# A change to a kernel

A Trainium2 kernel in raw Bass. Each change is traced through the code before it is run; then its result is given, and at the end why.

## The inputs

From the reference program:

~~~python
kernel_name = 'mk_seq_preln_d1_jaxref_r8_e7e0e7'
~~~

The reference program's inputs, by name, type and shape:

~~~text
L0_attn_x: float32 [8, 512, 128]
L0_attn_Wq: float32 [128, 1024]
L0_attn_bq: float32 [1024]
L0_attn_Wkv: float32 [128, 2048]
L0_attn_bkv: float32 [2048]
L0_attn_Wo: float32 [1024, 128]
L0_attn_bo: float32 [128]
L0_ffn_w1s: float32 [128, 512]
L0_ffn_w2s: float32 [128, 512]
L0_ffn_w3s: float32 [512, 128]
L0_ffn_W1: float32 [8, 128, 512]
L0_ffn_W2: float32 [8, 128, 512]
L0_ffn_W3: float32 [8, 512, 128]
L0_ffn_Wg: float32 [128, 8]
~~~

## The kernel

This version passes the check below. Parts that the changes do not touch are left out, as marked.

~~~python
from contextlib import ExitStack
import concourse.bass as bass
from concourse import mybir
F32 = mybir.dt.float32
F32R = mybir.dt.float32r
BF16 = mybir.dt.bfloat16
F16 = mybir.dt.float16
U32 = mybir.dt.uint32
I32 = mybir.dt.int32
ALU = mybir.AluOpType
ACT = mybir.ActivationFunctionType
AX_X = mybir.AxisListType.X
P = 128
BATCH, SEQ, EMB = 8, 512, 128
HEADS, DHEAD = 16, 64
HALF = DHEAD // 2
GROUP = P // HALF
GROUPS = HEADS // GROUP
QT = SEQ // P
UNITS = [[(0, 0), (1, 0), (1, 1)], [(2, k) for k in range(3)], [(3, k) for k in range(4)]]
NU = len(UNITS)
STEPS = GROUP * NU
BSTEPS = GROUPS * STEPS
GW = GROUP * DHEAD
TILES = BATCH * QT
EPS = 1e-5
EXPERTS, INTER = 8, 512
TOKENS = BATCH * SEQ
ROW = EMB + 1
NOBODY = TOKENS
RTILES = TILES + EXPERTS - 1
SLOTS = RTILES * P
CHUNK = INTER // P
RING = 8
AHEAD = 2
NEG = -1e30
# ... lines 37 to 49 stand in the diff
CHUNKS_PER_BATCH = sum(len(chunks_of(i)) for i in range(GROUPS))
assert CHUNKS_PER_BATCH % 2 == 0
def chunk_at(b, hg, kind, last=False):
    n = chunks_before(hg, kind, last)
    return FIRST_CHUNKS + CHUNKS_PER_BATCH * b + n, (FIRST_CHUNKS + n) % 2
def first_chunk(m):
    return m, m % 2
def end_chunk(i):
    m, bank = chunk_at(BATCH - 1, GROUPS - 1, WO, True)
    return m + 1 + i, (bank + 1 + i) % 2
def attention(nc, ctx, x, wqk, wv, wo, bqk, bv, bo, tables, x_res, xn2, logits, xt2_all, zeros_to, consts):
    def sb(name, shape, dt):
        return ctx.enter_context(nc.sbuf_tensor(name, shape, dt))
# ... lines 63 to 69 stand in the diff
    wv_lo = sb("wv_lo", [P, NG, GW], F16)
    wo_hi = sb("wo_hi", [P, 2 * NG, EMB], F16)
    wo_lo = sb("wo_lo", [P, 2 * NG, EMB], F16)
    wo_raw = xn2[:, :, :].rearrange("p t r -> p (t r)")[:, 0:2 * NG * EMB].rearrange("p (g m) -> p g m", m=EMB)
    rope = sb("rope", [P, 2, 2, 2, SEQ], F32)
    bqk_s = sb("bqk_s", [P, NG, 4], F32)
    bv_s = sb("bv_s", [P, 2 * NG], F32)
    bo_s = sb("bo_s", [P, 1], F32)
    ident = consts["ident"]
    ident_b = sb("ident_b", [P, P], BF16)
    causal = sb("causal", [P, P], BF16)
    zero_row = sb("zero_row", [P, ROW], F32)
    bias_col = sb("bias_col", [P, 1], F32)
    acc = sb("acc", [P, SEQ], F32)
    stats = sb("stats", [P, QT, 6], F32)
    mv = sb("mv", [P, QT, 2], F32)
    veps = sb("veps", [P, QT], F32)
    mhalf = sb("mhalf", [P, QT], F32)
    wait_pad = sb("wait_pad", [P, 1], F32)
    rstd = sb("rstd", [P, QT], F32)
    xn = sb("xn", [P, QT, EMB], F32)
    stats2 = sb("stats2", [P, QT, 6], F32)
    mv2 = sb("mv2", [P, QT, 2], F32)
    veps2 = sb("veps2", [P, QT], F32)
    rstd2 = sb("rstd2", [P, QT], F32)
    xn2_t = sb("xn2_t", [P, QT, EMB], F32)
    xt2 = sb("xt2", [P, SEQ], F32)
    wg_s = sb("wg_s", [P, EXPERTS], F32)
    xt_hi = sb("xt_hi", [P, 2, SEQ], F16)
    xt_lo = sb("xt_lo", [P, 2, SEQ], F16)
    k_half = sb("k_half", [P, 2, SEQ], F32)
# ... lines 101 to 109 stand in the diff
    up = sb("up", [P, 2], I32)
    down = sb("down", [P, 2], I32)
    rope_down = sb("rope_down", [P, 1], F32)
    o_up = sb("o_up", [P, 1], F32)
    o_down = sb("o_down", [P, 1], F32)
    w_up, wo_up = (up[:, i:i + 1].bitcast(F32) for i in range(2))
    w_down, wo_down = (down[:, i:i + 1].bitcast(F32) for i in range(2))
    w_pieces = ((wqk_hi, wqk_lo, 0, 1), (wv_hi, wv_lo, 0, 1), (wqk_hi, wqk_lo, 1, 2), (wqk_hi, wqk_lo, 2, NG), (wv_hi, wv_lo, 1, NG))
    def w_piece(k):
        hi, lo, g0, g1 = w_pieces[k]
        first, wide = (0, 4 * P) if hi is wqk_hi else (NG * 4 * P, GW)
        flat = (lambda t: t[:, g0:g1, :, :].rearrange("p g k m -> p (g k m)")) if hi is wqk_hi else (
            lambda t: t[:, g0:g1, :].rearrange("p g m -> p (g m)"))
        return flat(hi), flat(lo), w_raw[:, first + g0 * wide:first + g1 * wide]
    probs = [sb(f"probs{u}", [P, len(UNITS[u]) * P], F32) for u in range(NU)]
    pt_hi = [sb(f"pt_hi{u}", [P, len(UNITS[u]), P], F16) for u in range(NU)]
    pt_lo = [sb(f"pt_lo{u}", [P, len(UNITS[u]), P], F16) for u in range(NU)]
    negmax = sb("negmax", [P, 2, QT, GROUP], F32)
    rowsum = sb("rowsum", [P, 2, QT, GROUP], F32)
    recip = sb("recip", [P, QT, GROUP], F32)
    o_sb = sb("o_sb", [P, QT, GW], F32)
    ot_hi = sb("ot_hi", [P, 2, QT, P], F16)
    ot_lo = sb("ot_lo", [P, 2, QT, P], F16)
    with ExitStack() as pctx:
        ps_s = pctx.enter_context(nc.psum_tensor("ps_s", [P, 2, 512], F32))
        ps_pt = pctx.enter_context(nc.psum_tensor("ps_pt", [P, 2, 512], F32))
        ps_o = pctx.enter_context(nc.psum_tensor("ps_o", [P, 2, 2, GW], F32))
        ps_m = pctx.enter_context(nc.psum_tensor("ps_m", [P, 2, 512], F32))
        in_qkv = sem("in_qkv")
        in_rope = sem("in_rope")
        in_w = sem("in_w")
        in_next = sem("in_next")
# ... lines 142 to 146 left out
        wsplit = sem("wsplit")
# ... lines 148 to 151 left out
        chunk = sem("chunk")
# ... lines 153 to 162 left out
        qmul = sem("qmul")
        qad = sem("qad")
        qam = sem("qam")
        radd = sem("radd")
        rhi = sem("rhi")
        rlo = sem("rlo")
        stacked = [sem(f"stacked{h}") for h in range(GROUP)]
        wsum = sem("wsum")
# ... lines 171 to 190 left out
        otd = sem("otd")
# ... lines 192 to 195 left out
        resd = sem("resd")
        block = pctx.enter_context(nc.Block())
        def tiles_of(u):
            blocks = UNITS[u]
            return [(i, slice(P * min(n for n, b in enumerate(blocks) if b[0] == i),
                              P * (1 + max(n for n, b in enumerate(blocks) if b[0] == i))))
                    for i in sorted({b[0] for b in blocks})]
        def place(j):
            return j % NU, (j % STEPS) // NU, (j // STEPS) % 2
        @block.sync
        def _(sp):
            xr = x.rearrange("b (t p) e -> p (b t) e", p=P)
            sp.dma_start(x_res[:, QT:2 * QT, :], xr[:, 0:QT, :]).then_inc(in_x0, 16)
            sp.dma_start(w_raw[:, 0:4 * NG * P], wqk).then_inc(in_qkv, 16)
            sp.dma_start(w_raw[:, 4 * NG * P:4 * NG * P + NG * GW], wv).then_inc(in_qkv, 16)
            sp.dma_start(ident[:, :], tables["ident"]).then_inc(in_qkv, 16)
            sp.dma_start(bqk_s[:, :, :], bqk).then_inc(in_qkv, 16)
            sp.dma_start(rope[:, :, :, :, :], tables["rope"]).then_inc(in_rope, 16)
            for dst, src in ((wo_raw.rearrange("p g m -> p (g m)"), wo), (bv_s[:, :], bv),
                             (bo_s[:, :], bo.rearrange("(e o) -> e o", o=1)), (ident_b[:, :], tables["ident_b"]),
                             (causal[:, :], tables["causal"]), (wg_s[:, :], tables["wg"])):
                sp.dma_start(dst, src).then_inc(in_w, 16)
            next_consts = [name for name in consts if name != "ident"]
            for name in next_consts:
                sp.dma_start(consts[name][:, :], tables[name]).then_inc(in_next, 16)
            sp.dma_start(x_res[:, 2 * QT:, :], xr[:, QT:, :]).then_inc(in_x, 16)
            def stack_head(G, h):
                used = STEPS * (G - 1) + NU * (h + 1)
                if not isinstance(G, int):
                    used = sp.snap(used)
                if h == 0:
                    sp.wait_ge(rlo, 2 * G + 2)
# ... lines 228 to 234 stand in the diff
                    back = bass.AP(tensor=src.tensor, offset=src.offset + 3 * SEQ,
                                   ap=[list(src.ap[0]), [-SEQ, 3], [1, SEQ]])
                    sp.dma_start(low, back).then_inc(stacked[h], 16)
            def save_xn2(b):
                dst = xn2[:, bass.ds(b * QT, QT), 0:EMB] if isinstance(b, int) else xn2_slot(b)
                x_off = b * (P * SEQ) if isinstance(b, int) else sp.snap(b * (P * SEQ))
                sp.wait_ge(ln2, 13 * b + 13)
                sp.dma_start(dst, xn2_t[:, :, :]).then_inc(xn2_saved, 16)
                x_dst = bass.AP(tensor=xt2_all.tensor, offset=x_off, ap=[[SEQ, P], [1, SEQ]])
                sp.wait_ge(xt2d, b + 1)
                sp.dma_start(x_dst, xt2[:, :]).then_inc(xt2_saved, 16)
            def xn2_slot(b):
                full = xn2[:, 0:QT, 0:EMB]
                return bass.AP(tensor=full.tensor, offset=sp.snap(b * (QT * ROW)), ap=[list(a) for a in full.ap])
            def batch(b, last):
                for hg in range(NG - 1 if last else NG):
                    for h in range(GROUP):
                        stack_head(NG * b + hg + 1, h)
                    if hg == 1:
                        save_xn2(b)
            sp.sem_inc(xn2_saved, 16)
            sp.sem_inc(xt2_saved, 16)
            for h in range(GROUP):
                stack_head(0, h)
            sp.wait_ge(const, 7)
            sp.dma_start(zeros_to, zero_row[:, :].rearrange("p (o r) -> p o r", o=1).broadcast_to([P, SLOTS // P, ROW])).then_inc(filled, 16)
            for b in range(BATCH):
                batch(b, b == BATCH - 1)
            save_xn2(BATCH)
            for sm, v in ((xn2_saved, 16 * (BATCH + 2)), (xt2_saved, 16 * (BATCH + 2)), (filled, 16),
                          (in_next, 16 * len(next_consts))):
                sp.wait_ge(sm, v)
        @block.gpsimd
        def _(pool):
# ... lines 269 to 286 left out
                    nc.gpsimd.tensor_scalar(veps2[:, :], mv2[:, :, 1], EPS, 1.0, ALU.add, ALU.mult).then_inc(ln2, 1)
                pool.wait_ge(ln2, 13 * b + 9)
                nc.gpsimd.tensor_tensor(rstd2[:, :], veps2[:, :], mhalf[:, :], ALU.pow).then_inc(ln2_rstd, 1)
            def normalised(out, slot, mv, rstd, ln, ln_rstd, n):
                pool.wait_ge(ln_rstd, n + 1)
                xs = x_res[:, bass.ds(slot * QT, QT), :]
                by_row = lambda a: a.unsqueeze(2).broadcast_to([P, QT, EMB])
                nc.gpsimd.tensor_tensor(out[:, :, :], xs, by_row(mv[:, :, 0]), ALU.subtract).then_inc(ln, 2)
                pool.wait_ge(ln, 13 * n + 11)
                nc.gpsimd.tensor_tensor(out[:, :, :], out[:, :, :], by_row(rstd[:, :]), ALU.mult).then_inc(ln, 2)
            def norm_rows(n):
                rstd_of(n)
                pool.wait_ge(xt_h, n)
                normalised(xn, n + 1, mv, rstd, ln, ln_rstd, n)
            def norm2_rows(b):
                rstd2_of(b)
                pool.wait_ge(xn2_saved, 16 * b + 16)
                pool.wait_ge(xt2_saved, 16 * b + 16)
                normalised(xn2_t, b, mv2, rstd2, ln2, ln2_rstd, b)
            def k_products(G):
                for ab in range(2):
                    pool.wait_ge(kbd, 2 * G + ab + 1)
                    nc.gpsimd.tensor_tensor(prod[:, 0, ab, :, :], k_half[:, ab:ab + 1, :].broadcast_to([P, 2, SEQ]),
                                            rope[:, 0, ab, :, :], ALU.mult).then_inc(kmul, 1)
            def q_first(G):
                pool.wait_ge(qad, G - 1)
                pool.wait_ge(radd, 2 * G)
                nc.gpsimd.tensor_tensor(prod[:, 1, 0, :, :], qa_half[:, :].unsqueeze(1).broadcast_to([P, 2, SEQ]),
                                        rope[:, 1, 0, :, :], ALU.mult).then_inc(qam, 1)
            def rotate(G, kq):
                if kq:
                    pool.wait_ge(qam, G)
                pool.wait_ge(qmul if kq else kmul, G + 3 if kq else 2 * G + 2)
# ... lines 320 to 345 stand in the diff
                    norm2_rows(norm2)
# ... lines 347 to 354 stand in the diff
                        group_work(NG * b + hg + 1, b + 1 if hg == 0 and not last else None,
                                   b if hg == 1 else None, not (last and hg == NG - 2))
            rstd_of(0)
            pool.wait_ge(roped, 2)
            k_products(0)
            k_products(1)
            rotate(1, 0)
            for b in range(BATCH):
                batch(b, b == BATCH - 1)
            rstd2_of(BATCH)
        @block.scalar
        def _(act):
# ... lines 367 to 373 stand in the diff
            def xt_high(b, at):
                m, bank = at
                act.wait_ge(chunk, m + 1)
                nc.scalar.copy(xt_hi[:, b % 2, :], ps_m[:, bank, :]).then_inc(xt_h, 1)
            def xt2_copy(b, at):
                m, bank = at
                act.wait_ge(chunk, m + 1)
                act.wait_ge(xt2_saved, 16 * b + 16)
# ... lines 382 to 388 stand in the diff
                if not first:
                    act.wait_ge(kmul, 2 * (G - 1) + ab + 1)
                nc.scalar.activation(k_half[:, ab, :], ps_m[:, bank, :], ACT.Identity, bias=bqk_s[:, hg, ab:ab + 1]).then_inc(kbd, 1)
            def q_bias(G, hg, at):
                m, bank = at
                act.wait_ge(chunk, m + 1)
                act.wait_ge(qam, G - 1)
                nc.scalar.activation(qa_half[:, :], ps_m[:, bank, :], ACT.Identity, bias=bqk_s[:, hg, QA:QA + 1]).then_inc(qad, 1)
            def v_first(G, c, par, at, first):
                m, bank = at
                act.wait_ge(chunk, m + 1)
                if not first:
                    act.wait_ge(pvd, STEPS * (G - 1) + 3)
                nc.scalar.activation(v_parts[:, par, 0, 2 * c:2 * c + 2, :].rearrange("p t d -> p (t d)"), ps_m[:, bank, :],
                                     ACT.Copy, scale=V_DOWN).then_inc(v1, 1)
            def exp(n, j):
                u, h, par = place(j)
                act.wait_ge(maxed, n + 1)
                act.wait_ge(turned, n + 1)
                for i, cols in tiles_of(u):
                    last = nc.scalar.activation(probs[u][:, cols], ps_s[:, j % 2, cols], ACT.Exp, bias=negmax[:, par, i, h:h + 1],
                                                accum_out=rowsum[:, par, i, h:h + 1])
                last.then_inc(expd, 1)
            def pt_high(n, j):
                u = j % NU
                act.wait_ge(turned, n + 4)
                act.wait_ge(pvd, n + 1)
                nc.scalar.copy(pt_hi[u][:, :, :].rearrange("p k q -> p (k q)"),
                               ps_pt[:, j % 2, 0:len(UNITS[u]) * P]).then_inc(pthi, 1)
            def ot_copy(c, at):
                m, bank = at
                act.wait_ge(chunk, m + 1)
                nc.scalar.copy(ot_hi[:, :, 2 * c:2 * c + 2, :].rearrange("p f t q -> p f (t q)"),
                               ps_m[:, bank, :].rearrange("p (f q) -> p f q", f=2)).then_inc(otd, 1)
            def batch(b, last):
                for hg in range(NG):
                    tail = last and hg == NG - 1
                    G = NG * b + hg + 1
                    for t in range(STEPS):
                        j = STEPS * hg + t
                        if not (last and j + 2 >= BSTEPS):
                            exp(BSTEPS * b + j + 2, j + 2)
                        if not (last and j + 1 >= BSTEPS):
                            pt_high(BSTEPS * b + j + 1, j + 1)
                        for c in range(2):
                            if t == SLOT_OF[(OT0, OT1)[c]]:
                                ot_copy(c, chunk_at(b, hg, OT0 + c, last))
                        if not tail:
# ... lines 437 to 451 stand in the diff
                w_high(k)
            act.wait_ge(in_rope, 16)
            nc.scalar.activation(rope[:, 0, :, :, :], rope[:, 0, :, :, :], ACT.Copy, scale=rope_down[:, :]).then_inc(roped, 1)
            act.wait_ge(scaled, 2)
            for ab in range(2):
                k_bias(0, ab, 0, first_chunk(1 + ab), True)
            w_high(2)
            for c in range(2):
                v_first(0, c, 0, first_chunk(5 + c), True)
            act.wait_ge(in_w, 96)
            nc.scalar.activation(probs[2][:, :].bitcast(BF16).rearrange("p (g m) -> p g m", m=EMB), wo_raw, ACT.Square,
                                 accum_out=w_sum[:, 1:2]).then_inc(wosum, 1)
            high(0, 0)
            for ab in range(2):
                k_bias(1, ab, 1, first_chunk(8 + ab), False)
            high(0, 1)
            for k in range(3, len(w_pieces)):
                w_high(k)
            act.wait_ge(woscaled, 1)
            nc.scalar.activation(wo_hi[:, :, :], wo_raw, ACT.Copy, scale=wo_up).then_inc(woh, 1)
            exp(0, 0)
            exp(1, 1)
            pt_high(0, 0)
            for b in range(BATCH):
                batch(b, b == BATCH - 1)
            for c in range(2):
                ot_copy(c, end_chunk(c))
            xt2_copy(BATCH, end_chunk(4))
        @block.vector
        def _(dve):
            dve.sem_inc(ptlo, 2)
            dve.sem_inc(normed, 1)
# ... lines 484 to 509 left out
            def xt_low(b, bank):
                dve.wait_ge(xt_h, b + 1)
                nc.vector.tensor_tensor(xt_lo[:, b % 2, :], ps_m[:, bank, :], xt_hi[:, b % 2, :], ALU.subtract).then_inc(xt_l, 1)
            def q_products(G, ab, hg, at, first):
                m, bank = at
                dve.wait_ge(chunk, m + 1)
                if not first:
                    dve.wait_ge(radd, 2 * G)
                nc.vector.scalar_tensor_tensor(
                    out=prod[:, 1, ab, :, :], in0=ps_m[:, bank, :].rearrange("p (o s) -> p o s", o=1).broadcast_to([P, 2, SEQ]),
                    scalar=bqk_s[:, hg, QA + ab:QA + ab + 1], in1=rope[:, 1, ab, :, :],
                    op0=ALU.add, op1=ALU.mult).then_inc(qmul, 1)
            def scales(k, norm, done, ready):
                dve.wait_ge(done, 1)
                n = [expo[:, k, i:i + 1] for i in range(6)]
                steps = ((n[0], norm.bitcast(I32), 23, None, ALU.arith_shift_right, None),
# ... lines 526 to 530 left out
                for i, (out, src, x, y, op, then) in enumerate(steps):
                    if i:
                        dve.wait_ge(ready, min(i, 4))
                    kinds = {} if then is None else {"op1": then}
                    nc.vector.tensor_scalar(out, src, x, y, op, **kinds).then_inc(ready, 1)
# ... lines 536 to 539 left out
            def w_low(k):
                hi, lo, raw = w_piece(k)
                dve.wait_ge(wsplit_hi, k + 1)
                nc.vector.scalar_tensor_tensor(out=lo, in0=raw, scalar=w_up, in1=hi, op0=ALU.mult, op1=ALU.subtract).then_inc(wsplit, 1)
# ... lines 544 to 563 left out
            def normalise(g, c):
                dve.wait_ge(pvd, STEPS * g + (STEPS - NU + 1 if c == 0 else STEPS) + 3)
                nc.vector.tensor_tensor(
                    o_sb[:, 2 * c:2 * c + 2, :].rearrange("p t (h d) -> p (t h) d", d=DHEAD),
                    ps_o[:, c, :, :].rearrange("p t (h d) -> p (t h) d", d=DHEAD),
                    recip[:, 2 * c:2 * c + 2, :].rearrange("p t h -> p (t h)").unsqueeze(2).broadcast_to([P, 2 * GROUP, DHEAD]),
                    ALU.mult).then_inc(normed, 1)
            def ot_low(G, c, at):
                m, bank = at
                dve.wait_ge(otd, 2 * G + c + 1)
                hi = ot_hi[:, :, 2 * c:2 * c + 2, :].rearrange("p f t q -> p f (t q)")
                nc.vector.tensor_tensor(ot_lo[:, :, 2 * c:2 * c + 2, :].rearrange("p f t q -> p f (t q)"),
                                        ps_m[:, bank, :].rearrange("p (f q) -> p f q", f=2), hi, ALU.subtract).then_inc(otl, 1)
            def accumulate(hg, ordinal, at):
                m, bank = at
                dve.wait_ge(chunk, m + 1)
                if hg == 0:
                    nc.vector.tensor_scalar(acc[:, :], ps_m[:, bank, :], bias_col[:, :], None, ALU.add).then_inc(added, 1)
                else:
                    dve.wait_ge(added, ordinal + 1)
                    nc.vector.tensor_tensor(acc[:, :], ps_m[:, bank, :], acc[:, :], ALU.add).then_inc(added, 1)
            def residual(slot, at):
                m, bank = at
                dve.wait_ge(chunk, m + 1)
                xs = x_res[:, bass.ds(slot * QT, QT), :].rearrange("p t e -> p (t e)")
                nc.vector.scalar_tensor_tensor(out=xs, in0=ps_m[:, bank, :], scalar=o_down[:, :], in1=xs, op0=ALU.mult,
                                               op1=ALU.add).then_inc(resd, 1)
            def batch(b, last):
                for hg in range(NG):
                    tail = last and hg == NG - 1
                    g = NG * b + hg
                    for t in range(STEPS):
                        j = STEPS * hg + t
                        if t == STEPS - 1:
                            normalise(g, 0)
                        if not (last and j + 3 >= BSTEPS):
                            rowmax(BSTEPS * b + j + 3, j + 3)
                        if t == 0:
                            normalise(g - 1, 1)
# ... lines 603 to 609 stand in the diff
                                    v_low(g + 1, c, (hg + 1) % 2, chunk_at(b, hg, (V01, V23)[c], last)[1])
                        for c in range(2):
                            if t == SLOT_OF[OT0 + c]:
                                ot_low(g, c, chunk_at(b, hg, OT0 + c, last))
# ... lines 614 to 620 stand in the diff
                            if t == 4:
                                dve.wait_ge(resd, b + 1)
                                nc.vector.memset(wait_pad[:, :], 0.0)
                                ln_stats(b, b, stats2, mv2, ln2)
                        if hg == 2 and t == SLOT_OF[LG]:
# ... lines 626 to 633 stand in the diff
            ln_apply(1, 0, xn, mv, rstd, ln, ln_rstd)
            scales(0, ps_m[:, 1, 0:1], wnorm, scaling)
            nc.vector.tensor_scalar(rope_down[:, :], w_down, 1.0 / X_UP, None, ALU.mult).then_inc(scaled, 1)
            w_low(0)
            xt_low(0, 0)
            bqk_flat = bqk_s[:, :, :].rearrange("p g k -> p (g k)")
            nc.vector.tensor_scalar(bqk_flat, bqk_flat, w_up, X_UP, ALU.mult, ALU.mult).then_inc(scaled, 1)
            w_low(1)
            dve.wait_ge(in_rope, 16)
            dve.wait_ge(scaled, 1)
            rope_q = rope[:, 1, :, :, :].rearrange("p a h s -> p (a h s)")
            nc.vector.tensor_scalar(rope_q, rope_q, rope_down[:, :], None, ALU.mult).then_inc(roped, 1)
            dve.wait_ge(roped, 2)
            for ab in range(2):
                q_products(0, ab, 0, first_chunk(3 + ab), True)
            w_low(2)
            for c in range(2):
                v_low(0, c, 0, first_chunk(5 + c)[1])
            for kq in range(2):
                dve.wait_ge(qmul if kq else kmul, 2)
                nc.vector.tensor_tensor(rot[:, kq, :, :], prod[:, kq, 0, :, :], prod[:, kq, 1, :, :], ALU.add).then_inc(radd, 1)
# ... lines 655 to 661 stand in the diff
                w_low(k)
            scales(1, ps_s[:, 1, 0:1], wonorm, woscaling)
            nc.vector.tensor_scalar(o_up[:, :], w_up, wo_up, X_UP * V_DOWN, ALU.mult, ALU.mult).then_inc(woscaled, 1)
            nc.vector.tensor_scalar(o_down[:, :], w_down, wo_down, 1.0 / (X_UP * V_DOWN), ALU.mult, ALU.mult).then_inc(woscaled, 1)
            dve.wait_ge(woscaled, 2)
            dve.wait_ge(bsum, 1)
            nc.vector.scalar_tensor_tensor(out=bias_col[:, :], in0=ps_s[:, 0, 0:1], scalar=bo_s[:, :], in1=o_up[:, :],
                                           op0=ALU.add, op1=ALU.mult).then_inc(biased, 1)
            dve.wait_ge(woh, 1)
            nc.vector.scalar_tensor_tensor(out=wo_lo[:, :, :], in0=wo_raw, scalar=wo_up, in1=wo_hi[:, :, :],
                                           op0=ALU.mult, op1=ALU.subtract).then_inc(wol, 1)
            for n in range(3):
                rowmax(n, n)
            pt_low(0, 0)
            dve.wait_ge(in_x, 16)
            for b in range(BATCH):
                batch(b, b == BATCH - 1)
            normalise(NG * BATCH - 1, 1)
            for c in range(2):
                ot_low(NG * BATCH, c, end_chunk(c))
            accumulate(NG - 1, NG * BATCH, end_chunk(2))
            residual(BATCH, end_chunk(3))
            dve.wait_ge(resd, BATCH + 1)
            ln_stats(BATCH, BATCH, stats2, mv2, ln2)
            ln_veps(BATCH, mv2, veps2, ln2, 1.0)
            dve.wait_ge(xn2_saved, 16 * BATCH + 16)
            ln_apply(BATCH, BATCH, xn2_t, mv2, rstd2, ln2, ln2_rstd)
            take_logits(BATCH, end_chunk(5))
        @block.tensor
        def _(pe):
            pe.sem_inc(turned, 3)
            pe.sem_inc(pvd, 3)
# ... lines 694 to 697 left out
            def bank_read(kind, g, hg, b, last):
                order = [(i, k) for i in range(NG) for k in chunks_of(i, last)]
                at = order.index((hg, kind))
# ... lines 701 to 706 left out
                if before in (KA, KB):
                    pe.wait_ge(kbd, 2 * (g + 2) + 1 + before - KA)
                elif before == QA:
                    pe.wait_ge(qad, g + 1)
                elif before == QB:
                    pe.wait_ge(qmul, g + 4)
                elif before in (OT0, OT1):
                    pe.wait_ge(otl, 2 * g + 1 + before - OT0)
                elif before in (V01, V23):
                    pe.wait_ge(v2, 2 * (g + 1) + 1 + before - V01)
                elif before == WO:
                    pe.wait_ge(added, g + 2)
                elif before == BACK:
                    pe.wait_ge(resd, b + 1)
                elif before == LNT:
                    pe.wait_ge(xt_l, b + 2)
                elif before == LN2:
                    pe.wait_ge(xt2d, b + 1)
                elif before == LG:
                    pe.wait_ge(lgd, b + 1)
            def project_qk(kind, hg, bank, x):
                split3(ps_m[:, bank, :], wqk_hi[:, hg, kind, :], wqk_lo[:, hg, kind, :], xt_hi[:, x, :], xt_lo[:, x, :]).then_inc(chunk, 1)
            def project_v(c, hg, bank, x):
                for u in range(2):
                    t = 2 * c + u
                    last = split3(ps_m[:, bank, u * GW:(u + 1) * GW], xt_hi[:, x, t * P:(t + 1) * P], xt_lo[:, x, t * P:(t + 1) * P],
                                  wv_hi[:, hg, :], wv_lo[:, hg, :])
                last.then_inc(chunk, 1)
            def project(kind, G, bank):
                hg, x = G % NG, G // NG % 2
                if kind <= QB:
                    project_qk(kind, hg, bank, x)
                else:
                    project_v(0 if kind == V01 else 1, hg, bank, x)
# ... lines 741 to 766 left out
            def scores(n, j, g):
                u, h, _ = place(j)
                if u == 0:
                    pe.wait_ge(stacked[h], 64 * (g + 1))
# ... lines 771 to 788 left out
            def values(n, j, g):
# ... lines 790 to 795 left out
                for blk, (i, k) in enumerate(UNITS[u]):
                    out = ps_o[:, i // 2, i % 2, h * DHEAD:(h + 1) * DHEAD]
                    for pt, parts in ((pt_hi[u], (0, 1)), (pt_lo[u], (0,))):
                        for v in parts:
                            last = nc.tensor.matmul(out, pt[:, blk, :], v_parts[:, par, v, k, h * DHEAD:(h + 1) * DHEAD],
                                                    start=(k == 0 and pt is pt_hi[u] and v == 0),
                                                    stop=(k == i and pt is pt_lo[u]))
                last.then_inc(pvd, 1)
            def issue(kind, g, hg, b, bank):
                if kind in (KA, KB, QA):
                    if hg == 2:
                        pe.wait_ge(xt_l, b + 2)
                    project(kind, g + 2, bank)
                elif kind in (QB, V01, V23):
                    project(kind, g + 1, bank)
                elif kind in (OT0, OT1):
                    turn_o(kind - OT0, 2 * g + kind - OT0 + 1, bank)
                elif kind == BACK:
                    pe.wait_ge(added, g + 1)
                    turn_back(bank)
                elif kind == LNT:
                    turn_x(b + 1, xn, ln, bank)
                elif kind == LN2:
                    turn_x(b, xn2_t, ln2, bank)
                elif kind == LG:
                    router(b, bank)
            def batch(b, last):
                for hg in range(NG):
                    g = NG * b + hg
                    for t in range(STEPS):
# ... lines 826 to 831 left out
                        wo_bank = chunk_at(b, hg, WO, last)[1]
                        if t == SLOT_OF[WO]:
                            out_project((hg + NG - 1) % NG, 1, wo_bank).then_inc(chunk, 1)
                        for kind in chunks_of(hg, last):
                            if t == SLOT_OF[kind] and kind != WO:
                                bank_read(kind, g, hg, b, last)
                                issue(kind, g, hg, b, chunk_at(b, hg, kind, last)[1])
                        if t == SLOT_OF[WO] - 1:
                            bank_read(WO, g, hg, b, last)
# ... lines 841 to 846 left out
            pe.wait_ge(wsum, 1)
            nc.tensor.matmul(ps_m[:, 1, 0:1], ones_f[:, :], w_sum[:, 0:1], start=True, stop=True).then_inc(wnorm, 1)
            pe.wait_ge(wsplit, 1)
            pe.wait_ge(xt_l, 1)
            project(KA, 0, 1)
            for m, (kind, hg, read, value) in enumerate((
                    (KB, 0, xt_l, 1), (QA, 0, kbd, 1), (QB, 0, kbd, 2), (V01, 0, qmul, 1),
                    (V23, 0, qmul, 2), (QA, 1, v2, 1), (KA, 1, v2, 2), (KB, 1, qmul, 3))):
                if kind == V01:
                    pe.wait_ge(wsplit, 2)
                if kind == QA and hg == 1:
                    pe.wait_ge(wsplit, 3)
                pe.wait_ge(read, value)
                project(kind, hg, m % 2)
# ... lines 861 to 865 left out
            nc.tensor.matmul(ps_s[:, 1, 0:1], ones_f[:, :], w_sum[:, 1:2], start=True, stop=True).then_inc(wonorm, 1)
            pe.wait_ge(wsplit, len(w_pieces))
# ... lines 868 to 887 left out
def mixture(nc, ctx, x_res, xn2, logits, xt2_all, routed, base, w_shared, w_experts, consts, out):
    def sb(name, shape, dt):
        return ctx.enter_context(nc.sbuf_tensor(name, shape, dt))
# ... lines 891 to 893 left out
    WALL = 3 * INTER
# ... lines 895 to 897 left out
    w_raw = sb("w_raw", [P, 2, WALL], F32)
# ... lines 899 to 916 left out
    xt_raw = sb("xt_raw", [P, 2, SEQ], F32)
    xt_hi = sb("fxt_hi", [P, 2, SEQ], F32R)
    xt_lo = sb("fxt_lo", [P, 2, SEQ], F32R)
# ... lines 920 to 980 left out
    def _(sp):
        for v in range(2):
# ... lines 983 to 985 left out
            sp.dma_start(w_raw[:, v, :], w_experts[v]).then_inc(in_w[v], 16)
# ... lines 987 to 990 left out
        def pair(k, last):
            for v in range(2):
                b = 2 * k + v
                if not last:
                    e_off = (b + 2) * (P * WALL)
                    x_off = (b + 3) * (P * SEQ)
                    sp.wait_ge(sxl, b + 1)
                    sp.dma_start(xt_raw[:, v, :], bass.AP(tensor=xt2_all.tensor, offset=x_off, ap=[[SEQ, P], [1, SEQ]])
                                 ).then_inc(in_x[v], 16)
                    sp.wait_ge(wlo, b + 1)
                    sp.dma_start(w_raw[:, v, :], bass.AP(tensor=w_experts.tensor, offset=e_off, ap=[[WALL, P], [1, WALL]])
                                 ).then_inc(in_w[v], 16)
            for v in range(2):
                b = 2 * k + v
                dst, src = base[bass.ds(b * SEQ, SEQ), :], x_res[:, bass.ds((b + 1) * QT, QT), :]
# ... lines 1006 to 1009 left out
                sp.dma_start(dst, src).then_inc(based, 16)
# ... lines 1011 to 1027 left out
    def _(pool):
        nc.gpsimd.memset(yt[:, 1, :], 0.0).then_inc(zero, 1)
        pool.wait_ge(slotted, 2)
        for b in range(BATCH):
# ... lines 1032 to 1036 left out
            for first in range(0, WALL, PIECE):
                part = slice(first, first + PIECE)
                ins = nc.gpsimd.tensor_tensor(we_lo[:, b, part], w_raw[:, b % 2, part], we_hi[:, b, part].bitcast(F32), ALU.subtract)
# ... lines 1040 to 1068 left out
    def _(act):
        act.sem_inc(sye, 2)
        act.wait_ge(in_ws, 16)
        nc.scalar.copy(ws_hi[:, :], ws_raw[:, :]).then_inc(wshi, 1)
        def x_high(k, v):
            act.wait_ge(in_x[v], 16 * k + 16)
            nc.scalar.copy(xt_hi[:, v, :], xt_raw[:, v, :]).then_inc(sxh, 1)
# ... lines 1076 to 1079 left out
        def h_high(s, p):
            act.wait_ge(shm, s + 3)
            act.wait_ge(syc, s + 1)
            nc.scalar.copy(ht_hi[:, p, :], hid[:, p, :]).then_inc(shh, 1)
        def w_high(k, v):
            act.wait_ge(in_w[v], 16 * k + 16)
            e = 2 * k + v
            nc.scalar.copy(we_hi[:, bass.ds(e, 1), :].rearrange("p o w -> p (o w)"), w_raw[:, v, :]).then_inc(whi, 1)
        def y_copy(b, v):
            act.wait_ge(syc, CHUNK * b + CHUNK + 2)
            act.wait_ge(syt, b + 1)
            nc.scalar.copy(yt[:, v, :], ps_y[:, v, :]).then_inc(sye, 1)
# ... lines 1092 to 1111 left out
        def row_high(j, v):
            act.wait_ge(rxt, j + 1)
            nc.scalar.copy(rxt_hi[:, v % 2, :], ps_x[:, 0:P]).then_inc(rxh, 1)
# ... lines 1115 to 1118 left out
        def turned_high(j, v):
            act.wait_ge(rht, j + 1)
            nc.scalar.copy(ht_hi[:, v % 2, :], ps_t[:, :]).then_inc(rhh, 1)
# ... lines 1122 to 1138 left out
    def _(dve):
# ... lines 1140 to 1171 left out
        src, d = 0, 1
        while d < T:
            V.tensor_copy(cum[1 - src][:, :, 0:d], cum[src][:, :, 0:d])
            link(V.tensor_tensor(cum[1 - src][:, :, d:], cum[src][:, :, d:], cum[src][:, :, 0:T - d], ALU.add))
            src, d = 1 - src, 2 * d
        link(V.tensor_tensor(excl[:, :, :], counts, cum[src][:, :, :], ALU.subtract))
        link(V.tensor_scalar(count_i[:, :], cum[src][:, :, T - 1], float(P - 1), None, ALU.add))
# ... lines 1179 to 1371 left out
def build(nc, t, out):
    dram = lambda name, shape: nc.dram_tensor(name, shape, F32, kind="Internal").ap()
    routed = dram("routed", [SLOTS, ROW])
    base = dram("base", [TOKENS, EMB])
    xt2_all = dram("xt2_all", [BATCH + 1, P, SEQ])
    with ExitStack() as ctx:
        sb = lambda name, shape, dt: ctx.enter_context(nc.sbuf_tensor(name, shape, dt))
# ... lines 1379 to 1390 left out
def kernel(**inputs):
# ... lines 1392 to 1397 left out
    def halves(w):
        w = w.reshape(w.shape[0], GROUPS, GROUP, 2, HALF)
        return w.transpose(0, 1, 3, 2, 4).reshape(w.shape[0], GROUPS, 2, P)
    wq, wkv = a["L0_attn_Wq"], a["L0_attn_Wkv"]
    wqk = np.concatenate([halves(wkv[:, :H * D]), halves(wq)], axis=2).reshape(P, -1)
    bqk = np.concatenate([halves(a["L0_attn_bkv"][None, :H * D]), halves(a["L0_attn_bq"][None])], axis=2)
    inv = (np.float32(1.0) / np.float32(10000.0) ** (np.arange(0, D, 2, dtype=np.float32) / np.float32(D))).astype(np.float32)
    ang = np.arange(SEQ, dtype=np.float32)[:, None] * inv[None, :]
    cos, sin = (np.tile(f(ang).astype(np.float32).T, (GROUP, 1)) for f in (np.cos, np.sin))
# ... lines 1407 to 1431 left out
    t = {k: nc.dram_tensor(k + "_dram", v.shape, _mybir.dt.from_np(v.dtype), kind="ExternalInput").ap() for k, v in arrays.items()}
    out = nc.dram_tensor("out_dram", a["L0_attn_x"].shape, F32, kind="ExternalOutput").ap()
# ... lines 1434 to 1436 left out
~~~

## The check

Each version is built for the chip and then run in the instruction-level simulator with its race detector on. The run must end, and the outputs must be finite and agree with the reference within bounds. A version can fail by a data race, a semaphore race, a deadlock, NaN or inf, wrong values, a read of memory that it has not written, or a refusal by the build. The simulator fills memory that was never written with NaN and refuses most reads of bytes that still belong to an earlier tile. The race detector takes semaphore waits and drains, with what follows from them, as order. Queue order serves between TensorE's matmuls and transposes, except in the row-tile case below; on another engine it does not order a compute instruction's write after an earlier compute instruction's read, whatever the distance. It also counts as data races, when nothing orders them, two engines on one PSUM bank and 32-partition quadrant, reads included; two matmuls from different row tiles of one tiling mode into one bank and quadrant; and two Pool instructions in which different Q7 cores both read or both write the same 16 partitions, the cores being counted from each operand's start partition. A wait on an engine's compute instruction covers its earlier compute instructions. Most reads of SBUF or PSUM bytes last written under another tensor's name are refused, padding included.

## Change 1, to the kernel above

~~~diff
--- before.py
+++ after.py
@@ -37,13 +37,13 @@
 X_UP = 2.0 ** 12
 V_DOWN = 2.0 ** -16
 KA, KB, QA, QB, OT0, OT1, V01, V23, WO, BACK, LNT, LN2, LG = range(13)
-SLOT_OF = {QB: 0, OT0: 1, OT1: 2, LNT: 3, BACK: 3, QA: 4, KA: 5, KB: 6, WO: 8, V01: 9, V23: 10, LN2: 11, LG: 11}
+SLOT_OF = {QB: 0, OT0: 1, OT1: 2, BACK: 3, LNT: 7, QA: 4, KA: 5, KB: 6, WO: 8, V01: 9, V23: 10, LN2: 11, LG: 11}
 FIRST_CHUNKS = 10
 def chunks_of(hg, last=False):
     kinds = [OT0, OT1, WO]
     kinds += [] if last and hg == GROUPS - 1 else [QB, V01, V23]
     kinds += [] if last and hg >= GROUPS - 2 else [KA, KB, QA]
-    kinds += {1: [BACK, LN2], 2: [LG] if last else [LG, LNT]}.get(hg, [])
+    kinds += {1: [BACK, LN2] if last else [BACK, LN2, LNT], 2: [LG]}.get(hg, [])
     return sorted(kinds, key=lambda k: (SLOT_OF[k], -k))
 def chunks_before(hg, kind, last=False):
     return sum(len(chunks_of(i, last)) for i in range(hg)) + chunks_of(hg, last).index(kind)
@@ -63,7 +63,6 @@
     def sem(name):
         return ctx.enter_context(nc.semaphore(name))
     NG = GROUPS
-    w_raw = sb("aw_raw", [P, NG * (4 * P + GW)], F32)
     wqk_hi = sb("wqk_hi", [P, NG, 4, P], F16)
     wqk_lo = sb("wqk_lo", [P, NG, 4, P], F16)
     wv_hi = sb("wv_hi", [P, NG, GW], F16)
@@ -101,9 +100,10 @@
     qa_half = sb("qa_half", [P, SEQ], F32)
     prod = sb("prod", [P, 2, 2, 2, SEQ], F32)
     rot = sb("rot", [P, 2, 2, SEQ], F32)
-    halves = sb("halves", [P, 2, 4, SEQ], F32R)
+    halves = [sb(f"halves{i}", [P, 2, 4, SEQ], F32R) for i in range(2)]
     stack = [sb(f"stack{h}", [P, 3, SEQ], F32R) for h in range(GROUP)]
     v_parts = sb("v_parts", [P, 2, 2, QT, GW], F16)
+    w_raw = halves[1][:, :, :, :].rearrange("p a k s -> p (a k s)").bitcast(F32)[:, 0:NG * (4 * P + GW)]
     w_sum = sb("w_sum", [P, 2], F32)
     ones_f = sb("ones_f", [P, P], F32)
     expo = sb("expo", [P, 2, 6], I32)
@@ -228,7 +228,7 @@
                 if not isinstance(G, int) or G > 0:
                     sp.wait_ge(scored, used)
                 for ab in range(2):
-                    src = halves[HALF * h:HALF * (h + 1), ab, :, :].bitcast(F32)
+                    src = halves[G % 2][HALF * h:HALF * (h + 1), ab, :, :].bitcast(F32)
                     dst = stack[h][HALF * ab:HALF * (ab + 1), :, :].bitcast(F32)
                     sp.dma_start(dst, src[:, 0:3, :]).then_inc(stacked[h], 16)
                     low = stack[h][2 * HALF + HALF * ab:2 * HALF + HALF * (ab + 1), :, :].bitcast(F32)
@@ -320,26 +320,20 @@
                 pool.wait_ge(rlo, 2 * (G - 1) + kq + 1)
                 nc.gpsimd.tensor_tensor(rot[:, kq, :, :], prod[:, kq, 0, :, :], prod[:, kq, 1, :, :],
                                         ALU.add).then_inc(radd, 1)
-            def high(G, kq):
-                pool.wait_ge(radd, 2 * G + kq + 1)
-                if kq == 0:
-                    for h in range(GROUP):
-                        pool.wait_ge(stacked[h], 64 * G)
-                nc.gpsimd.tensor_copy(halves[:, :, kq, :], rot[:, kq, :, :]).then_inc(rhi, 1)
             def k_low(G):
                 pool.wait_ge(rhi, 2 * G + 1)
-                nc.gpsimd.tensor_tensor(halves[:, :, 3, :], rot[:, 0, :, :], halves[:, :, 0, :].bitcast(F32),
+                nc.gpsimd.tensor_tensor(halves[G % 2][:, :, 3, :], rot[:, 0, :, :], halves[G % 2][:, :, 0, :].bitcast(F32),
                                         ALU.subtract).then_inc(rlo, 1)
             def q_low(G):
                 pool.wait_ge(rhi, 2 * G + 2)
-                nc.gpsimd.tensor_tensor(halves[:, :, 2, :], rot[:, 1, :, :], halves[:, :, 1, :].bitcast(F32),
+                nc.gpsimd.tensor_tensor(halves[G % 2][:, :, 2, :], rot[:, 1, :, :], halves[G % 2][:, :, 1, :].bitcast(F32),
                                         ALU.subtract).then_inc(rlo, 1)
             def group_work(G, norm=None, norm2=None, next_k=True):
-                high(G, 0)
+                rotate(G, 1)
                 k_low(G)
-                rotate(G, 1)
-                high(G, 1)
                 q_low(G)
+                if norm is not None:
+                    norm_rows(norm)
                 if next_k:
                     q_first(G + 1)
                 if norm2 is not None:
@@ -347,8 +341,6 @@
                 if next_k:
                     k_products(G + 1)
                     rotate(G + 1, 0)
-                if norm is not None:
-                    norm_rows(norm)
             def batch(b, last):
                 for hg in range(NG):
                     if not (last and hg == NG - 1):
@@ -367,7 +359,7 @@
             act.sem_inc(expd, 3)
             act.wait_ge(in_qkv, 64)
             squares = rot[:, :, :, :].rearrange("p k h s -> p (k h s)").bitcast(BF16)
-            nc.scalar.activation(squares[:, 0:NG * (4 * P + GW)], w_raw[:, :], ACT.Square, accum_out=w_sum[:, 0:1]).then_inc(wsum, 1)
+            nc.scalar.activation(squares[:, 0:NG * (4 * P + GW)], w_raw, ACT.Square, accum_out=w_sum[:, 0:1]).then_inc(wsum, 1)
             def w_high(k):
                 hi, _, raw = w_piece(k)
                 nc.scalar.activation(hi, raw, ACT.Copy, scale=w_up).then_inc(wsplit_hi, 1)
@@ -382,7 +374,12 @@
                 nc.scalar.copy(xt2[:, :], ps_m[:, bank, :]).then_inc(xt2d, 1)
             def high(G, kq):
                 act.wait_ge(radd, 2 * G + kq + 1)
-                nc.scalar.copy(halves[:, :, kq, :], rot[:, kq, :, :]).then_inc(rhi, 1)
+                if G == 1:
+                    act.wait_ge(wsplit, len(w_pieces))
+                if G > 1:
+                    for h in range(GROUP):
+                        act.wait_ge(stacked[h], 64 * (G - 1))
+                nc.scalar.copy(halves[G % 2][:, :, kq, :], rot[:, kq, :, :]).then_inc(rhi, 1)
             def k_bias(G, ab, hg, at, first):
                 m, bank = at
                 act.wait_ge(chunk, m + 1)
@@ -437,15 +434,19 @@
                             for c in range(2):
                                 if t == SLOT_OF[(V01, V23)[c]]:
                                     v_first(G, c, (hg + 1) % 2, chunk_at(b, hg, (V01, V23)[c], last), False)
+                            if t == 0:
+                                high(G, 0)
+                            if t == 3:
+                                high(G, 1)
                         if t == SLOT_OF[QA] and not (last and hg >= NG - 2):
-                            q_bias(G + 1, (hg + 2) % NG, chunk_at(b, hg, QA))
+                            q_bias(G + 1, (hg + 2) % NG, chunk_at(b, hg, QA, last))
                         for kind in (KA, KB):
                             if t == SLOT_OF[kind] and not (last and hg >= NG - 2):
-                                k_bias(G + 1, kind, (hg + 2) % NG, chunk_at(b, hg, kind), False)
+                                k_bias(G + 1, kind, (hg + 2) % NG, chunk_at(b, hg, kind, last), False)
                         if hg == 1 and t == SLOT_OF[LN2]:
-                            xt2_copy(b, chunk_at(b, hg, LN2))
-                        if hg == 2 and not last and t == SLOT_OF[LNT]:
-                            xt_high(b + 1, chunk_at(b, hg, LNT))
+                            xt2_copy(b, chunk_at(b, hg, LN2, last))
+                        if hg == 1 and not last and t == SLOT_OF[LNT]:
+                            xt_high(b + 1, chunk_at(b, hg, LNT, last))
             xt_high(0, first_chunk(0))
             act.wait_ge(scaled, 1)
             for k in range(2):
@@ -603,7 +604,7 @@
                         if not (last and j + 1 >= BSTEPS):
                             pt_low(BSTEPS * b + j + 1, j + 1)
                         if t == SLOT_OF[QB] and not tail:
-                            q_products(g + 1, 1, (hg + 1) % NG, chunk_at(b, hg, QB), False)
+                            q_products(g + 1, 1, (hg + 1) % NG, chunk_at(b, hg, QB, last), False)
                         if not tail:
                             for c in range(2):
                                 if t == SLOT_OF[(V01, V23)[c]]:
@@ -614,7 +615,7 @@
                         if t == SLOT_OF[WO]:
                             accumulate((hg + NG - 1) % NG, g, chunk_at(b, hg, WO, last))
                         if hg == 1 and t == SLOT_OF[BACK]:
-                            residual(b, chunk_at(b, hg, BACK))
+                            residual(b, chunk_at(b, hg, BACK, last))
                         if t == STEPS - 2:
                             reciprocals(g, hg % 2)
                         if hg == 1:
@@ -626,8 +627,8 @@
                             take_logits(b, chunk_at(b, hg, LG, last))
                         if hg == 0 and t == 3 and not last:
                             ln_stats(b + 2, b + 1, stats, mv, ln)
-                        if hg == 2 and not last and t == SLOT_OF[LNT]:
-                            xt_low(b + 1, chunk_at(b, hg, LNT)[1])
+                        if hg == 1 and not last and t == SLOT_OF[LNT]:
+                            xt_low(b + 1, chunk_at(b, hg, LNT, last)[1])
             dve.wait_ge(in_x0, 16)
             ln_stats(1, 0, stats, mv, ln)
             ln_veps(0, mv, veps, ln, X_UP ** -2)
@@ -655,7 +656,7 @@
             q_products(1, 0, 1, first_chunk(7), False)
             for kq in range(2):
                 dve.wait_ge(rhi, kq + 1)
-                nc.vector.tensor_tensor(halves[:, :, 2 if kq else 3, :], rot[:, kq, :, :], halves[:, :, kq, :].bitcast(F32),
+                nc.vector.tensor_tensor(halves[0][:, :, 2 if kq else 3, :], rot[:, kq, :, :], halves[0][:, :, kq, :].bitcast(F32),
                                         ALU.subtract).then_inc(rlo, 1)
             dve.wait_ge(in_w, 96)
             for k in range(3, len(w_pieces)):
~~~

### Trace

1. Hunks in order.
   - `SLOT_OF`/`chunks_of`: LNT moves from hg 2 slot 3 to hg 1 slot 7, and is absent in the last batch.
   - `w_raw`: its own tensor goes; it becomes a view of `halves[1]`. `halves` becomes two tensors.
   - SP `stack_head`: source is `halves[G % 2]`.
   - Pool: `high` removed; `k_low`/`q_low` index `G % 2`; `group_work` runs `rotate(G, 1)` first and `norm_rows` before `q_first`.
   - ACT: `high` takes waits on `wsplit` and `stacked`, and is called at t 0 and t 3; `last` is passed to several `chunk_at`; `xt_high` moves to hg 1.
   - DVE: `last` is passed on, `xt_low` moves to hg 1, setup subtracts use `halves[0]`.

2. Shapes and space. GROUP = 4, GROUPS = 4, STEPS = 12. `halves[1]` holds 2*4*512 = 4096 words per partition; the view needs 4*(512+256) = 3072, in bounds. The F32R to F32 bitcast keeps width, so neither DMA casts. Growth is 16384 - 12288 = 4096 bytes. The printed attention tensors sum to about 162,000 bytes. `x_res` and `xn2`, at about 36 tiles each, add some 37,000, and logits about 1,200. That is near 200 KB, against roughly 208 KiB (212,992 bytes) usable by the Trainium skill's SBUF page. Some consts are unseen, but the margin is about 12 KiB.

3. Chunk numbering. Per group there are 9 kinds; BACK, LN2, LNT and LG make 40 per batch, as before and even. hg 1 runs QB, OT0, OT1, BACK, QA, KA, KB, LNT, WO, V01, V23, LN2. In the last batch LNT is missing, so WO and later kinds in hg 1 move by one. Do all users agree? PE uses `chunk_at(b, hg, kind, last)`; `q_products`, `q_bias`, `k_bias`, `xt2_copy`, `residual` now pass `last`; `v_first`, `v_low`, `ot_*`, `accumulate`, `take_logits` did already. First, middle and last batch agree.

4. Bank reuse. LNT's predecessor on its bank is KA, guarded by `kbd`. WO's is KB: `bank_read(WO...)` comes at t 7, after LNT is issued. V01's is LNT: `pe.wait_ge(xt_l, b + 2)`, met by `xt_low(b + 1)`. V23's is WO and LN2's is V01, each with a branch. hg 2 becomes the ordinary sequence plus LG. ACT and DVE both read the LNT bank, but `xt_low` waits `xt_h, b + 1`. The wrap in `bank_read` lies partly in left-out lines; its kinds at the boundaries are unchanged.

5. Is xt_hi slot (b+1)%2 free at hg 1? `project` uses x = G//4 % 2. Batch b-1's last projections are for G = 4b-1, issued as V23 at g = 4b-2. `xt_high` waits for the LNT chunk, issued later on PE, so they are covered. First use is at hg 2, G = 4b+4, behind `xt_l, b + 2`.

6. Does LNT's data arrive? PE's turn at hg 1 t 7 needs xn from `norm_rows(b+1)`, in `group_work(4b+1)` during hg 0. It depends on `ln_stats(b + 2, b + 1)`, DVE hg 0 t 3, and `xt_h` at b+1, which the previous LNT supplied. Pool reaches it after `q_low(4b+1)`, which needs ACT `high` at t 3. All lie before hg 1 t 7. The xn overwrite is behind `pool.wait_ge(xt_h, n)`, which follows the earlier chunk's completion.

7. The w_raw alias: could `high(1, 0)` overwrite weights still being read? ACT's own reads are not ordered before its later write by the queue. It does `act.wait_ge(wsplit, len(w_pieces))`, that is 5. Each `w_low(k)` waits `wsplit_hi, k + 1`, so the fifth implies every `w_high` and every DVE read is done. The Square precedes `w_up` through `wsum` and `wnorm`, and is also an earlier ACT instruction. Pool's `k_low(1)` and `q_low(1)` write slots 3 and 2 after `rhi` 3 and 4, inheriting the order. Both views belong to the same tensor name, and slots outside the 3072 words are written before the stack DMAs read them, since `stack_head(1, 0)` waits `rlo` 4.

8. Double buffer. `high(2, 0)` rewrites `halves[0]`: waits `stacked[h] >= 64`, one `stack_head` being 4 DMAs of 16. That means group 0's DMAs read everything, and they were issued after `rlo` 2, so DVE's reads are done too. Middle: G = 17 waits 1024 = groups 0 to 15, whose last, 15, used `halves[1]`. Last: G = 31 waits 1920. Could group G-1's increments meet the count early? `stack_head(G-1, h)` waits `scored` for group G-2's head h, which PE computes only after `stacked[h] >= 64*(G-1)`. No mixing. Pool lost its own `stacked` wait, but `rhi, 2 * G + 1` follows ACT's wait.

9. rot and prod. `rotate(G, 1)` now runs before `k_low(G)`, writing `rot[:, 1]`; it waits `rlo` 2G, so `q_low(G-1)` and, through `rhi`, `high(G-1, 1)` are finished. `rotate(G+1, 0)` waits `rlo` 2G+1, after `k_low(G)`. `radd` rises 2G+1, 2G+2 in that order, on Pool after DVE's first two (`rotate(1, 0)` needs `rlo` 1, which DVE issues after both adds). `rhi` is now ACT only.

10. Can the new ACT waits close a cycle? G = 1, t 0: `radd` 3 comes from Pool's setup; `wsplit` 5 from DVE's setup. t 3: `radd` 4 needs `rotate(1, 1)`: `qam` 1 (its initial increment is in left-out lines; the old `rotate(1, 1)` needed it too) and `qmul` 4, from `q_products(1, 1)` at DVE t 0, whose chunk is PE slot 0. No later ACT work is needed. At hg 2 t 0, `high(4b+3, 0)` needs `group_work(4b+2)` finished: `q_first` needs `q_bias` at hg 1 t 4, `norm2_rows` needs DVE stats at hg 1 t 4 and the save of batch b-1, `k_products` needs `k_bias` at hg 1 t 5 and 6. All precede it. `stacked` for group G-2 needs `rlo` 2G-2 and scores of G-3. Then `q_low` feeds `stack_head(G)`, needed by PE near t 10, well after ACT t 3. The last group is skipped on ACT by `not tail` and on Pool by the matching test.

11. Operands: the ACT copy from `rot` (SBUF) into F32R is the form `high(0, ...)` used already; Pool touches no PSUM. No printed use of undivided `halves` remains in attention.

12. Weighing: no fault was found. The riskiest access is ACT's write of `halves[1]` over the raw weights, closed by `act.wait_ge(wsplit, len(w_pieces))`; the reuse of each buffer is closed by `act.wait_ge(stacked[h], 64 * (G - 1))`. Residual risk is in the left-out bank wrap and the unseen consts' space. The forecast is a pass.

Verdict before the run: it passes the check (chance of passing: 84 in 100).

### Result

The version passed the check. It also gave the right result on a Trainium2 chip.

## Why change 1 passed

A near version failed with a data race:

~~~text
PsumBankConflict: PSUM bank conflict (core 0): DVE READ(ps_m) and the earlier Activation READ(ps_m) both use PSUM bank 7, partitions 0-31, and nothing orders them: the earlier instruction is Activation instruction #1154 and engine DVE is only synchronized with Activation instructions through #1149.
Prior Instruction I-4810 : ACT TensorCopy wait:S[chunk]>=312 out=[dt.float16@ot_hi_set:[[1024, 128], [512, 2], [1, 256]]] in=[dt.float32@ps_m_set+512:[[1024, 128], [1, 512]]]  update:S[otd]++1
[cut]
~~~

From that version to this one:

~~~diff
--- before.py
+++ after.py
@@ -440,12 +440,12 @@
                                 high(G, 1)
                         if t == SLOT_OF[QA] and not (last and hg >= NG - 2):
-                            q_bias(G + 1, (hg + 2) % NG, chunk_at(b, hg, QA))
+                            q_bias(G + 1, (hg + 2) % NG, chunk_at(b, hg, QA, last))
                         for kind in (KA, KB):
                             if t == SLOT_OF[kind] and not (last and hg >= NG - 2):
-                                k_bias(G + 1, kind, (hg + 2) % NG, chunk_at(b, hg, kind), False)
+                                k_bias(G + 1, kind, (hg + 2) % NG, chunk_at(b, hg, kind, last), False)
                         if hg == 1 and t == SLOT_OF[LN2]:
-                            xt2_copy(b, chunk_at(b, hg, LN2))
+                            xt2_copy(b, chunk_at(b, hg, LN2, last))
                         if hg == 1 and not last and t == SLOT_OF[LNT]:
-                            xt_high(b + 1, chunk_at(b, hg, LNT))
+                            xt_high(b + 1, chunk_at(b, hg, LNT, last))
             xt_high(0, first_chunk(0))
             act.wait_ge(scaled, 1)
@@ -605,5 +605,5 @@
                             pt_low(BSTEPS * b + j + 1, j + 1)
                         if t == SLOT_OF[QB] and not tail:
-                            q_products(g + 1, 1, (hg + 1) % NG, chunk_at(b, hg, QB), False)
+                            q_products(g + 1, 1, (hg + 1) % NG, chunk_at(b, hg, QB, last), False)
                         if not tail:
                             for c in range(2):
@@ -616,5 +616,5 @@
                             accumulate((hg + NG - 1) % NG, g, chunk_at(b, hg, WO, last))
                         if hg == 1 and t == SLOT_OF[BACK]:
-                            residual(b, chunk_at(b, hg, BACK))
+                            residual(b, chunk_at(b, hg, BACK, last))
                         if t == STEPS - 2:
                             reciprocals(g, hg % 2)
@@ -629,5 +629,5 @@
                             ln_stats(b + 2, b + 1, stats, mv, ln)
                         if hg == 1 and not last and t == SLOT_OF[LNT]:
-                            xt_low(b + 1, chunk_at(b, hg, LNT)[1])
+                            xt_low(b + 1, chunk_at(b, hg, LNT, last)[1])
             dve.wait_ge(in_x0, 16)
             ln_stats(1, 0, stats, mv, ln)
~~~

The easiest place to break is the chunk numbering in the last batch. LNT now sits in hg 1 at slot 7 and is dropped when `last` holds, so WO, V01, V23 and LN2 of hg 1 and QB, OT0 and OT1 of hg 2 come one lower and in the other bank than in an ordinary batch; the chunks after those move further, since QA, KA and KB of hg 2 are dropped as well. `chunk_at(b, hg, QB, last)` keeps the reader in step with PE.

The near version omitted `last` there. For hg 2 of batch 7, QB is number 10 + 280 + 20 = 310, bank 0; without `last`, 21 replaces 20, giving chunk 311, bank 1. That is OT0's chunk, which `ot_copy` reads after `wait:S[chunk]>=312` at `ps_m+512`, as in I-4810. The cut message does not name the DVE instruction; it is likely `q_products`, which waits for the same count and not for `otd`. `ot_low` does wait for `otd`.

`xt2_copy` had the same slip: 310 instead of 309.

The rule is in the message and the PSUM page: two engines on one bank and quadrant need an order, reads included.

In the kernel before change 1 the same calls lacked `last`, but LNT stood in hg 2 at slot 3, after QB of hg 2 and LN2 of hg 1, so their numbers did not change.

The trace in hindsight. The forecast was right. Step 3 decided it: it asks whether all users agree and lists `q_products` and `xt2_copy` among those that "now pass `last`". It speaks only of kinds in hg 1 and leaves out that hg 2's QB moves too, the place where the near version broke; the last step ranked the `halves[1]` alias as riskier. 

Left-out lines carry part of step 2 (the consts' space), step 4 (the bank wrap) and step 10 (the first `qam` increment, and PE's need "near t 10"). The pass settles these for the simulator, and the right result on a chip agrees. The near version on a chip: not run.

To carry over. When a chunk that is skipped in the last batch moves earlier in the order, recompute number and bank for every reader after its new place, on each engine, with the last-batch flag that the writer uses.
